# Completion signalling of the transposed-activation DMA ring in the FFN output stage (SP, GPSIMD, TensorE)

A Trainium2 kernel in raw Bass, reviewed for correctness before it was run.

## The reference

~~~python
import numpy as np
import jax
import jax.numpy as jnp
def _softmax(x, axis=-1):
    return jax.nn.softmax(x, axis=axis)
def _gelu(x):
    return jax.nn.gelu(x, approximate=True)
def _silu(x):
    return jax.nn.silu(x)
def _sigmoid(x):
    return jax.nn.sigmoid(x)
def _layernorm(x, axis=-1, eps=1e-05):
    m = jnp.mean(x, axis=axis, keepdims=True)
    v = jnp.var(x, axis=axis, keepdims=True)
    return (x - m) / jnp.sqrt(v + eps)
def _scatter_add(tgt, idx, src, axis=0):
    return tgt.at[idx].add(src)
def _segment_sum(src, seg, n):
    return jax.ops.segment_sum(src, seg, n)
kernel_name = 'mk_xattn_ffn_d1_seqx_r8_db400c'
def setup_inputs(seed: int=0):
    np.random.seed(seed)
    _w = jnp.asarray
    def _rec_inputs():
        import jax
        import jax.numpy as jnp
        _rk = jax.random.key(seed)
        x = 7.22e-05 + 1 * jax.random.normal(jax.random.fold_in(_rk, 1), (4, 256, 256), jnp.float32)
        _lenS = 256 - jax.random.randint(jax.random.fold_in(_rk, 7), (4,), 0, max(1, 256 // 4) + 1, jnp.int32)
        _lenS2 = 256 - jax.random.randint(jax.random.fold_in(_rk, 8), (4,), 0, max(1, 256 // 4) + 1, jnp.int32)
        _ctx_1024P = jax.random.normal(jax.random.fold_in(_rk, 11), (4, 16, 128), jnp.float32)
        _ctx_1024c = jax.random.dirichlet(jax.random.fold_in(_rk, 511), 0.3 * jnp.ones((16,), jnp.float32), (4, 256))
        _ctx_1024t = jnp.einsum('bsk,bkd->bsd', _ctx_1024c, _ctx_1024P)
        _ctx_1024t = _ctx_1024t * jax.lax.rsqrt(jnp.mean(jnp.square(_ctx_1024t)) + 1e-12) * 0.953939
        ctx_1024 = 2.81802e-05 + 1.00001 * (_ctx_1024t + 0.3 * jax.random.normal(jax.random.fold_in(_rk, 611), (4, 256, 128), jnp.float32))
        return (x, ctx_1024)
    x, ctx_1024 = _rec_inputs()
    def _L0_xattn_setup():
        import jax, jax.numpy as jnp
        import numpy as np
        key = jax.random.key(seed)
        ks = jax.random.split(key, 6)
        B, L, N, C, D = (8, 64, 256, 128, 128)
        return {'teacher_logits': jax.random.normal(ks[0], (B, L, N), dtype=jnp.float32), 'teacher_features': jax.random.normal(ks[1], (B, N, C), dtype=jnp.float32), 'Wq': jax.random.normal(ks[2], (D, C), dtype=jnp.float32) * (1.0 / np.sqrt(C)), 'bq': jnp.zeros((D,), dtype=jnp.float32), 'Wk': jax.random.normal(ks[3], (D, C), dtype=jnp.float32) * (1.0 / np.sqrt(C)), 'bk': jnp.zeros((D,), dtype=jnp.float32)}
    _L0_xattn_all = _L0_xattn_setup()
    _L0_xattn_in = {k: v for k, v in _L0_xattn_all.items() if k in ('Wq', 'bq', 'Wk', 'bk')}
    del _L0_xattn_all
    def _L0_ffn_setup():
        import jax, jax.numpy as jnp
        import numpy as np
        D_MODEL = 256
        HIDDEN = 4 * D_MODEL
        B, S = (2, 512)
        def bit_linear(x, w, b):
            gamma_x = jnp.clip(jnp.max(jnp.abs(x), axis=-1, keepdims=True), 1e-05, None)
            scale_x = 127.0 / gamma_x
            x_dq = jnp.clip(jnp.round(x * scale_x), -128.0, 127.0) / scale_x
            x_ste = x + jax.lax.stop_gradient(x_dq - x)
            gamma_w = jnp.clip(jnp.mean(jnp.abs(w)), 1e-05, None)
            w_dq = jnp.clip(jnp.round(w / gamma_w), -1.0, 1.0) * gamma_w
            w_ste = w + jax.lax.stop_gradient(w_dq - w)
            return jnp.einsum('bsd,hd->bsh', x_ste, w_ste) + b
        key = jax.random.key(seed)
        ks = jax.random.split(key, 7)
        std = 0.02
        return {'x': jax.random.normal(ks[0], (B, S, D_MODEL), dtype=jnp.float32), 'gate_w': jax.random.normal(ks[1], (HIDDEN, D_MODEL), dtype=jnp.float32) * std, 'gate_b': jnp.zeros((HIDDEN,), dtype=jnp.float32), 'val_w': jax.random.normal(ks[2], (HIDDEN, D_MODEL), dtype=jnp.float32) * std, 'val_b': jnp.zeros((HIDDEN,), dtype=jnp.float32), 'out_w': jax.random.normal(ks[3], (D_MODEL, HIDDEN), dtype=jnp.float32) * std, 'out_b': jnp.zeros((D_MODEL,), dtype=jnp.float32)}
    _L0_ffn_all = _L0_ffn_setup()
    _L0_ffn_in = {k: v for k, v in _L0_ffn_all.items() if k in ('gate_w', 'gate_b', 'val_w', 'val_b', 'out_w', 'out_b')}
    del _L0_ffn_all
    return {'x': x, 'ctx_1024': ctx_1024, 'L0_xattn_Wq': _L0_xattn_in['Wq'], 'L0_xattn_bq': _L0_xattn_in['bq'], 'L0_xattn_Wk': _L0_xattn_in['Wk'], 'L0_xattn_bk': _L0_xattn_in['bk'], 'L0_ffn_gate_w': _L0_ffn_in['gate_w'], 'L0_ffn_gate_b': _L0_ffn_in['gate_b'], 'L0_ffn_val_w': _L0_ffn_in['val_w'], 'L0_ffn_val_b': _L0_ffn_in['val_b'], 'L0_ffn_out_w': _L0_ffn_in['out_w'], 'L0_ffn_out_b': _L0_ffn_in['out_b']}
def reference(x, ctx_1024, L0_xattn_Wq, L0_xattn_bq, L0_xattn_Wk, L0_xattn_bk, L0_ffn_gate_w, L0_ffn_gate_b, L0_ffn_val_w, L0_ffn_val_b, L0_ffn_out_w, L0_ffn_out_b):
    import jax
    import jax.numpy as jnp
    def _L0_xattn_ref(teacher_logits, teacher_features, Wq, bq, Wk, bk):
        import jax, jax.numpy as jnp
        import numpy as np
        query = jnp.einsum('bnc,dc->bnd', teacher_features, Wq) + bq
        key = jnp.einsum('bnc,dc->bnd', teacher_features, Wk) + bk
        energy = jnp.einsum('bnd,bmd->bnm', query, key)
        attention = jax.nn.softmax(energy, axis=-1)
        x_m = jnp.einsum('bln,bmn->blm', teacher_logits, attention)
        return x_m
    def _L0_ffn_ref(x, gate_w, gate_b, val_w, val_b, out_w, out_b):
        import jax, jax.numpy as jnp
        import numpy as np
        D_MODEL = 256
        HIDDEN = 4 * D_MODEL
        B, S = (2, 512)
        def bit_linear(x, w, b):
            gamma_x = jnp.clip(jnp.max(jnp.abs(x), axis=-1, keepdims=True), 1e-05, None)
            scale_x = 127.0 / gamma_x
            x_dq = jnp.clip(jnp.round(x * scale_x), -128.0, 127.0) / scale_x
            x_ste = x + jax.lax.stop_gradient(x_dq - x)
            gamma_w = jnp.clip(jnp.mean(jnp.abs(w)), 1e-05, None)
            w_dq = jnp.clip(jnp.round(w / gamma_w), -1.0, 1.0) * gamma_w
            w_ste = w + jax.lax.stop_gradient(w_dq - w)
            return jnp.einsum('bsd,hd->bsh', x_ste, w_ste) + b
        gate = jax.nn.silu(bit_linear(x, gate_w, gate_b))
        val = bit_linear(x, val_w, val_b)
        return bit_linear(gate * val, out_w, out_b)
    x = x + _L0_xattn_ref(_layernorm(x, axis=-1), ctx_1024, L0_xattn_Wq, L0_xattn_bq, L0_xattn_Wk, L0_xattn_bk)
    x = x + _L0_ffn_ref(_layernorm(x, axis=-1), L0_ffn_gate_w, L0_ffn_gate_b, L0_ffn_val_w, L0_ffn_val_b, L0_ffn_out_w, L0_ffn_out_b)
    return x
_drawn_inputs = setup_inputs
def setup_inputs(seed=0):
    import zlib
    import numpy as np
    out = dict(_drawn_inputs(seed))
    spreads = {'L0_xattn_bq': (0.0, 0.1),
     'L0_xattn_bk': (0.0, 2.0),
     'L0_ffn_gate_b': (0.0, 0.8),
     'L0_ffn_val_b': (0.0, 0.8),
     'L0_ffn_out_b': (0.0, 0.339)}
    factors = {'L0_ffn_gate_w': 6.306, 'L0_ffn_val_w': 5.962, 'L0_ffn_out_w': 5.443}
    for name, (base, spread) in spreads.items():
        noise = np.random.default_rng([zlib.crc32(name.encode()), seed]).standard_normal(out[name].shape)
        drawn = base * np.exp(spread * noise) if base else spread * noise
        out[name] = jnp.asarray(drawn.astype(out[name].dtype))
    for name, factor in factors.items():
        out[name] = (out[name] * factor).astype(out[name].dtype)
    return out
~~~

## The kernel before

This version failed with a semaphore race:

~~~text
SemaphoreRace: PE (I-911) waits for semaphore $171 pT_out >= 16, which can be met by SP (I-77) (incremented it to 16) and also by SP (I-79) (incremented it to 32): on hardware the wait may pass after either.
~~~

~~~python
from contextlib import ExitStack
import concourse.bass as bass
from concourse import mybir
ALU = mybir.AluOpType
ACT = mybir.ActivationFunctionType
AX = mybir.AxisListType
F32 = mybir.dt.float32
BF16 = mybir.dt.bfloat16
P = 128
MAGIC = 12582912.0
QMAX = 127.0
LN_EPS = 1e-5
GAMMA_MIN = 1e-5
def xattn_ffn(nc, x_tok, x_T, ctx_T, wqk, bqk, w_gate, w_val, w_out, b_hidden, b_out, out):
    T, D = x_tok.shape[1], x_tok.shape[2]
    B, NK, S = x_T.shape[1], x_T.shape[2], x_T.shape[3]
    DH = wqk.shape[2]
    HID = w_gate.shape[2]
    TB = T // B
    KD = D // P
    KH = HID // P
    HC = HID // 2
    NCH = 2 * HID // HC
    NPART = 3
    KB = NPART * NPART
    WN = KD * HID
    assert D == S == 256 and HC == 512 and NCH == 4 and KH * D == WN
    RING = 3
    WARM = 8
    LAG_T, LAG_O = 2, 3
    ctx = ExitStack()
    with ctx:
        def sb(name, shape, dt=F32):
            return ctx.enter_context(nc.sbuf_tensor(name, shape, dt))
        def sem(name):
            return ctx.enter_context(nc.semaphore(name))
        xt_sb = sb("xt_sb", [P, B, NK, S])
        x_sb = sb("x_sb", [P, T, D])
        ctx_sb = sb("ctx_sb", [P, B * S])
        wqk_sb = sb("wqk_sb", [P, 2, DH])
        bqk_sb = sb("bqk_sb", [P, 2])
        w_sb = [sb(f"w{n}_sb", [P, WN]) for n in ("gate", "val", "out")]
        w_clip = sb("w_clip", [P, WN], BF16)
        w_ter = [sb(f"w{n}_ter", [P, WN], BF16) for n in ("gate", "val", "out")]
        abs_junk = sb("abs_junk", [P, WN], BF16)
        bh_sb = sb("bh_sb", [NCH, HC])
        bh_rest = sb("bh_rest", [NCH, HC])
        bh_part = sb("bh_part", [NCH, NPART, HC], BF16)
        bias_rows = sb("bias_rows", [P, HC], BF16)
        bo_sb = sb("bo_sb", [P, D])
        ident = sb("ident", [P, P])
        ident16 = sb("ident16", [P, P], BF16)
        ones = sb("ones", [P, P])
        magic = sb("magic", [P, 1])
        qT = sb("qT", [P, B * S])
        kT = sb("kT", [P, B * S])
        prob = sb("prob", [P, B, TB, S])
        attT = sb("attT", [P, B, NK, S])
        nmax = sb("nmax", [P, B, TB])
        psumr = sb("psumr", [P, B, TB])
        prec = sb("prec", [P, B, TB])
        st1 = sb("st1", [P, T, 6])
        mv1 = sb("mv1", [P, T, 2])
        ve1 = sb("ve1", [P, T])
        rstd1 = sb("rstd1", [P, T])
        nm1 = sb("nm1", [P, T])
        nmr1 = sb("nmr1", [P, T])
        mhalf = sb("mhalf", [P, T])
        xc = sb("xc", [P, T, D])
        x2 = sb("x2", [P, T, D])
        x2b = sb("x2b", [P, T, D])
        st2 = sb("st2", [P, T, 6])
        mv2 = sb("mv2", [P, T, 2])
        ve2 = sb("ve2", [P, T])
        nm2 = sb("nm2", [P, T])
        rstd2 = sb("rstd2", [P, T])
        h = sb("h", [P, T, D])
        hq = sb("hq", [P, T, D], BF16)
        hmax = sb("hmax", [P, T])
        gam = sb("gam", [P, T])
        rgam = sb("rgam", [P, T])
        qs = sb("qs", [P, T])
        s_gv = sb("s_gv", [P, T, 2])
        r_gv = sb("r_gv", [P, T, NCH])
        r_rest = sb("r_rest", [P, T, NCH, NPART])
        r_cols = sb("r_cols", [P, T, P], BF16)
        hT = sb("hT", [P, T, KD + 1, P], BF16)
        asum = sb("asum", [P, 3])
        gw = sb("gw", [P, 3])
        rgw = sb("rgw", [P, 3])
        wdq = sb("wdq", [P, 3])
        wdi = sb("wdi", [P, NCH])
        warm = sb("warm", [P, HC], BF16)
        sil = sb("sil", [P, RING, HID])
        prod = sb("prod", [P, RING, HID])
        pq = sb("pq", [P, RING, HID], BF16)
        pT = sb("pT", [P, RING, HID], BF16)
        pmax = sb("pmax", [P, T])
        pgam = sb("pgam", [P, T])
        prg = sb("prg", [P, T])
        pqs = sb("pqs", [P, T])
        s_o = sb("s_o", [P, T])
        res = sb("res", [P, T, D])
        psG = ctx.enter_context(nc.psum_tensor("psG", [P, HID], F32))
        psV = ctx.enter_context(nc.psum_tensor("psV", [P, HID], F32))
        psT = ctx.enter_context(nc.psum_tensor("psT", [P, 2, HID], BF16))
        psO = ctx.enter_context(nc.psum_tensor("psO", [P, 2 * D], F32))
        psH = ctx.enter_context(nc.psum_tensor("psH", [P, 2 * D], F32))
        halves = [psG[:, 0:HC], psG[:, HC:HID], psV[:, 0:HC], psV[:, HC:HID]]
        ps_att = [psO[:], halves[3], psO[:], halves[3]]
        ps_y = [halves[0], halves[1], halves[2], psO[:]]
        ps_e = [psT[:, i, :].bitcast(F32) for i in range(2)]
        ps_hT = [psH[:, 192 * i:192 * (i + 1)].bitcast(BF16) for i in range(2)]
        ps_ws = psH[:, 400:403]
        l_wqk = sem("l_wqk")
        l_ctx = [sem(f"l_ctx{i}") for i in range(2)]
        l_w = [sem(f"l_w{n}") for n in ("gate", "val", "out")]
        l_x = [sem(f"l_x{i}") for i in range(2)]
        l_xt = [sem(f"l_xt{i}") for i in range(2)]
        l_bh, l_bo, l_rows = sem("l_bh"), sem("l_bo"), sem("l_rows")
        stored = sem("stored")
        cz, c_id, c_ones, c_magic, c_half = sem("cz"), sem("c_id"), sem("c_ones"), sem("c_magic"), sem("c_half")
        c_rows0, c_rcols, c_warm = sem("c_rows0"), sem("c_rcols"), sem("c_warm")
        bh_step = sem("bh_step")
        proj_done, proj_out = sem("proj_done"), sem("proj_out")
        e_done, max_done, exp_done, prec_done, norm_done = (sem(n) for n in (
            "e_done", "max_done", "exp_done", "prec_done", "norm_done"))
        attT_ps, attT_out, y_done, x2_done = (sem(n) for n in ("attT_ps", "attT_out", "y_done", "x2_done"))
        st1_done, mv1_done, rstd1_step, xc_done = (sem(n) for n in (
            "st1_done", "mv1_done", "rstd1_step", "xc_done"))
        st2_done, mv2_done, rstd2_step, h_done, hmax_done = (sem(n) for n in (
            "st2_done", "mv2_done", "rstd2_step", "h_done", "hmax_done"))
        gam_done, rgam_done, scales_done, hq_step, hq_done = (sem(n) for n in (
            "gam_done", "rgam_done", "scales_done", "hq_step", "hq_done"))
        qs_done = sem("qs_done")
        r_step, r_gv_done, x2b_done = sem("r_step"), sem("r_gv_done"), sem("x2b_done")
        hT_ps, hT_out = sem("hT_ps"), sem("hT_out")
        abs_done, wsum_done, gw_step, gw_done = (sem(n) for n in ("abs_done", "wsum_done", "gw_step", "gw_done"))
        round_done, clip_done, ter_done = sem("round_done"), sem("clip_done"), sem("ter_done")
        gate_done, val_done, sil_done, prod_done = (sem(n) for n in (
            "gate_done", "val_done", "sil_done", "prod_done"))
        pmax_done, pgam_step, pqs_done, pround_done, pq_done = (sem(n) for n in (
            "pmax_done", "pgam_step", "pqs_done", "pround_done", "pq_done"))
        pT_ps, pT_out, o_done, so_done, res_done = (sem(n) for n in (
            "pT_ps", "pT_out", "o_done", "so_done", "res_done"))
        out_t = out.rearrange("(t p) d -> p t d", p=P)
        block = ctx.enter_context(nc.Block())
        @block.sync
        def _(sp):
            hb = B // 2
            sp.dma_start(wqk_sb[:], wqk).then_inc(l_wqk, 16)
            sp.dma_start(ctx_sb[:, 0:hb * S], ctx_T[:, 0:hb * S]).then_inc(l_ctx[0], 16)
            sp.dma_start(bqk_sb[:], bqk).then_inc(l_wqk, 16)
            sp.dma_start(ctx_sb[:, hb * S:], ctx_T[:, hb * S:]).then_inc(l_ctx[1], 16)
            sp.dma_start(x_sb[:, 0:T // 2, :], x_tok[:, 0:T // 2, :]).then_inc(l_x[0], 16)
            sp.dma_start(x_sb[:, T // 2:, :], x_tok[:, T // 2:, :]).then_inc(l_x[1], 16)
            sp.dma_start(w_sb[0][:], w_gate.rearrange("p k h -> p (k h)")).then_inc(l_w[0], 16)
            sp.dma_start(xt_sb[:, 0:hb], x_T[:, 0:hb]).then_inc(l_xt[0], 16)
            sp.dma_start(bh_sb[:], b_hidden).then_inc(l_bh, 16)
            sp.dma_start(w_sb[1][:], w_val.rearrange("p k h -> p (k h)")).then_inc(l_w[1], 16)
            sp.dma_start(xt_sb[:, hb:], x_T[:, hb:]).then_inc(l_xt[1], 16)
            sp.dma_start(w_sb[2][:], w_out.rearrange("p k d -> p (k d)")).then_inc(l_w[2], 16)
            sp.dma_start(bo_sb[:], b_out.partition_broadcast(P)).then_inc(l_bo, 16)
            sp.wait_ge(bh_step, 5)
            sp.wait_ge(c_rows0, 1)
            for r in range(KB):
                sp.dma_start(bias_rows[r:r + 97:32, :], bh_part[:, r % NPART, :]).then_inc(l_rows, 16)
            for t in range(T + 2):
                if t < T:
                    sp.wait_ge(pq_done, t + 1)
                    if t >= RING:
                        sp.wait_ge(o_done, t - RING + 1)
                    sp.dma_start_transpose(pT[:, t % RING, :].rearrange("p (k m) -> p k m", m=P), pq[:, t % RING, :]).then_inc(pT_out, 16)
                if t >= 2:
                    sp.wait_ge(res_done, t - 1)
                    sp.dma_start(out_t[:, t - 2, :], res[:, t - 2, :]).then_inc(stored, 16)
            sp.wait_ge(stored, 16 * T)
        @block.gpsimd
        def _(pool):
            nc.gpsimd.memset(ident[:], 0.0).then_inc(cz, 1)
            nc.gpsimd.memset(mhalf[:], -0.5).then_inc(c_half, 1)
            pool.wait_ge(cz, 1)
            nc.gpsimd.affine_select(out=ident[:], in_=ident[:], compare_op=ALU.not_equal, fill=1.0, base=0,
                                    pattern=[[-1, P]], channel_multiplier=1).then_inc(c_id, 1)
            pool.wait_ge(c_id, 1)
            nc.gpsimd.tensor_copy(ident16[:], ident[:]).then_inc(c_id, 1)
            nc.gpsimd.memset(bias_rows[:], 0.0).then_inc(c_rows0, 1)
            nc.gpsimd.memset(r_cols[:], 0.0).then_inc(c_rcols, 1)
            def same(dst, src):
                return nc.gpsimd.tensor_scalar(dst, src, 1.0, 0.0, ALU.mult, ALU.add)
            def bias_parts():
                pool.wait_ge(l_bh, 16)
                same(bh_part[:, 0, :], bh_sb[:]).then_inc(bh_step, 1)
                pool.wait_ge(bh_step, 1)
                nc.gpsimd.tensor_tensor(bh_rest[:], bh_sb[:], bh_part[:, 0, :], ALU.subtract).then_inc(bh_step, 1)
                pool.wait_ge(bh_step, 2)
                same(bh_part[:, 1, :], bh_rest[:]).then_inc(bh_step, 1)
                pool.wait_ge(bh_step, 3)
                nc.gpsimd.tensor_tensor(bh_sb[:], bh_rest[:], bh_part[:, 1, :], ALU.subtract).then_inc(bh_step, 1)
                pool.wait_ge(bh_step, 4)
                same(bh_part[:, 2, :], bh_sb[:]).then_inc(bh_step, 1)
            def ln1(g):
                a, b = g * T // 2, (g + 1) * T // 2
                pool.wait_ge(mv1_done, b)
                nc.gpsimd.tensor_scalar(ve1[:, a:b], mv1[:, a:b, 1], LN_EPS, 1.0, ALU.add,
                                        ALU.mult).then_inc(rstd1_step, 1)
                nc.gpsimd.tensor_scalar(nm1[:, a:b], mv1[:, a:b, 0], -1.0, 0.0, ALU.mult,
                                        ALU.add).then_inc(rstd1_step, 1)
                pool.wait_ge(rstd1_step, 4 * g + 2)
                nc.gpsimd.tensor_tensor(rstd1[:, a:b], ve1[:, a:b], mhalf[:, a:b],
                                        ALU.pow).then_inc(rstd1_step, 1)
                pool.wait_ge(rstd1_step, 4 * g + 3)
                nc.gpsimd.tensor_tensor(nmr1[:, a:b], nm1[:, a:b], rstd1[:, a:b],
                                        ALU.mult).then_inc(rstd1_step, 1)
            def normalise(b):
                pool.wait_ge(prec_done, b + 1)
                for m in range(TB):
                    nc.gpsimd.tensor_scalar(prob[:, b, m, :], prob[:, b, m, :], prec[:, b, m:m + 1], 1.0,
                                            ALU.mult, ALU.mult).then_inc(norm_done, 1)
            def ln2(b):
                a, e = b * TB, (b + 1) * TB
                pool.wait_ge(mv2_done, e)
                nc.gpsimd.tensor_scalar(ve2[:, a:e], mv2[:, a:e, 1], LN_EPS, 1.0, ALU.add,
                                        ALU.mult).then_inc(rstd2_step, 1)
                nc.gpsimd.tensor_scalar(nm2[:, a:e], mv2[:, a:e, 0], -1.0, 0.0, ALU.mult,
                                        ALU.add).then_inc(rstd2_step, 1)
                pool.wait_ge(rstd2_step, 3 * b + 2)
                nc.gpsimd.tensor_tensor(rstd2[:, a:e], ve2[:, a:e], mhalf[:, a:e],
                                        ALU.pow).then_inc(rstd2_step, 1)
                pool.wait_ge(rstd2_step, 3 * b + 3)
                for t in range(a, e):
                    nc.gpsimd.tensor_scalar(h[:, t, :], x2[:, t, :], nm2[:, t:t + 1], rstd2[:, t:t + 1],
                                            ALU.add, ALU.mult).then_inc(h_done, 1)
            def quant(b):
                a, e = b * TB, (b + 1) * TB
                for t in range(a, e):
                    pool.wait_ge(hq_step, t + 1)
                    nc.gpsimd.tensor_scalar(hq[:, t, :], h[:, t, :], -MAGIC, 1.0, ALU.add,
                                            ALU.mult).then_inc(hq_done, 1)
                pool.wait_ge(r_gv_done, b + 1)
                cols = r_cols[:, a:e, :].rearrange("p t (q c) -> p t q c", c=32)
                whole = r_gv[:, a:e, :].unsqueeze(3).to_broadcast([P, TB, NCH, NPART])
                rest = r_rest[:, a:e]
                part = [cols[:, :, :, NPART * i:NPART * (i + 1)] for i in range(NPART)]
                same(part[0], whole).then_inc(r_step, 1)
                pool.wait_ge(r_step, 5 * b + 1)
                nc.gpsimd.tensor_tensor(rest, whole, part[0], ALU.subtract).then_inc(r_step, 1)
                pool.wait_ge(r_step, 5 * b + 2)
                same(part[1], rest).then_inc(r_step, 1)
                pool.wait_ge(r_step, 5 * b + 3)
                nc.gpsimd.tensor_tensor(rest, rest, part[1], ALU.subtract).then_inc(r_step, 1)
                pool.wait_ge(r_step, 5 * b + 4)
                same(part[2], rest).then_inc(r_step, 1)
            ln1(0)
            normalise(0)
            ln1(1)
            normalise(1)
            normalise(2)
            bias_parts()
            normalise(3)
            pool.wait_ge(c_rcols, 1)
            for b in range(B):
                ln2(b)
                quant(b)
            pool.wait_ge(l_bo, 16)
            for t in range(T):
                nc.gpsimd.tensor_tensor(x2b[:, t, :], x2[:, t, :], bo_sb[:], ALU.add).then_inc(x2b_done, 1)
                pool.wait_ge(pround_done, t + 1)
                if t >= RING:
                    pool.wait_ge(pT_out, 16*(t - RING + 1))
                nc.gpsimd.tensor_scalar(pq[:, t % RING, :], prod[:, t % RING, :], -MAGIC, 1.0, ALU.add,
                                        ALU.mult).then_inc(pq_done, 1)
        @block.vector
        def _(dve):
            nc.vector.memset(warm[:], 1.0).then_inc(c_warm, 1)
            nc.vector.memset(ones[:], 1.0).then_inc(c_ones, 1)
            nc.vector.memset(magic[:], MAGIC).then_inc(c_magic, 1)
            def stats1(g):
                dve.wait_ge(l_x[g], 16)
                a, b = g * T // 2, (g + 1) * T // 2
                for t in range(a, b):
                    nc.vector.bn_stats(st1[:, t, :], x_sb[:, t, :]).then_inc(st1_done, 1)
                for t in range(a, b):
                    dve.wait_ge(st1_done, t + 1)
                    nc.vector.bn_aggr(mv1[:, t, :], st1[:, t, :]).then_inc(mv1_done, 1)
            def row_max(b):
                dve.wait_ge(e_done, b + 1)
                nc.vector.tensor_reduce(nmax[:, b, :], ps_e[b % 2].rearrange("p (m n) -> p m n", m=TB),
                                        AX.X, ALU.max, negate=True).then_inc(max_done, 1)
            def invert_sum(b):
                dve.wait_ge(exp_done, TB * (b + 1))
                nc.vector.reciprocal(prec[:, b, :], psumr[:, b, :]).then_inc(prec_done, 1)
            def add_x(b):
                dve.wait_ge(y_done, b + 1)
                for i in range(TB):
                    t = b * TB + i
                    dve.wait_ge(xc_done, t + 1)
                    nc.vector.scalar_tensor_tensor(x2[:, t, :], ps_y[b][:, i * D:(i + 1) * D],
                                                   rstd1[:, t:t + 1], xc[:, t, :], ALU.mult,
                                                   ALU.add).then_inc(x2_done, 1)
                for t in range(b * TB, (b + 1) * TB):
                    dve.wait_ge(x2_done, t + 1)
                    nc.vector.bn_stats(st2[:, t, :], x2[:, t, :]).then_inc(st2_done, 1)
                for t in range(b * TB, (b + 1) * TB):
                    dve.wait_ge(st2_done, t + 1)
                    nc.vector.bn_aggr(mv2[:, t, :], st2[:, t, :]).then_inc(mv2_done, 1)
            def scales_a(b):
                a, e = b * TB, (b + 1) * TB
                dve.wait_ge(h_done, e)
                nc.vector.tensor_reduce(hmax[:, a:e], h[:, a:e, :], AX.X, ALU.max,
                                        apply_absolute_value=True).then_inc(hmax_done, 1)
                dve.wait_ge(hmax_done, b + 1)
                nc.vector.tensor_scalar(gam[:, a:e], hmax[:, a:e], GAMMA_MIN, None, ALU.max).then_inc(gam_done, 1)
                dve.wait_ge(gam_done, b + 1)
                nc.vector.reciprocal(rgam[:, a:e], gam[:, a:e]).then_inc(rgam_done, 1)
                dve.wait_ge(rgam_done, b + 1)
                nc.vector.tensor_scalar(qs[:, a:e], rgam[:, a:e], QMAX, None, ALU.mult).then_inc(qs_done, 1)
                dve.wait_ge(qs_done, b + 1)
                for t in range(a, e):
                    nc.vector.tensor_scalar(h[:, t, :], h[:, t, :], qs[:, t:t + 1], MAGIC, ALU.mult,
                                            ALU.add).then_inc(hq_step, 1)
            def scales_b(b):
                a, e = b * TB, (b + 1) * TB
                dve.wait_ge(gw_done, 2)
                nc.vector.tensor_tensor(r_gv[:, a:e, :], rgam[:, a:e].unsqueeze(2).to_broadcast([P, TB, NCH]),
                                        wdi[:].unsqueeze(1).to_broadcast([P, TB, NCH]),
                                        ALU.mult).then_inc(r_gv_done, 1)
                nc.vector.tensor_tensor(s_gv[:, a:e, :], gam[:, a:e].unsqueeze(2).to_broadcast([P, TB, 2]),
                                        wdq[:, 0:2].unsqueeze(1).to_broadcast([P, TB, 2]),
                                        ALU.mult).then_inc(scales_done, 1)
            def weight_scale(w):
                dve.wait_ge(wsum_done, w + 1)
                nc.vector.tensor_scalar(gw[:, w:w + 1], ps_ws[:, w:w + 1], 1.0 / (P * WN), GAMMA_MIN,
                                        ALU.mult, ALU.max).then_inc(gw_step, 1)
                dve.wait_ge(gw_step, 2 * w + 1)
                nc.vector.reciprocal(rgw[:, w:w + 1], gw[:, w:w + 1]).then_inc(gw_step, 1)
                nc.vector.tensor_scalar(wdq[:, w:w + 1], gw[:, w:w + 1], 1.0 / QMAX, None, ALU.mult)
                dve.wait_ge(gw_step, 2 * w + 2)
                if w < 2:
                    nc.vector.tensor_scalar(wdi[:, 2 * w:2 * w + 2], rgw[:, w:w + 1].to_broadcast([P, 2]), QMAX,
                                            None, ALU.mult).then_inc(gw_done, 1)
            def ternary(w):
                dve.wait_ge(round_done, w + 1)
                if w:
                    dve.wait_ge(ter_done, w)
                nc.vector.tensor_scalar(w_clip[:], w_sb[w][:], MAGIC, 1.0, ALU.subtract,
                                        ALU.min).then_inc(clip_done, 1)
                dve.wait_ge(clip_done, w + 1)
                nc.vector.tensor_scalar(w_ter[w][:], w_clip[:], -1.0, None, ALU.max).then_inc(ter_done, 1)
            stats1(0)
            row_max(0)
            row_max(1)
            stats1(1)
            invert_sum(0)
            row_max(2)
            invert_sum(1)
            row_max(3)
            weight_scale(0)
            invert_sum(2)
            ternary(0)
            add_x(0)
            invert_sum(3)
            scales_a(0)
            add_x(1)
            weight_scale(1)
            scales_b(0)
            ternary(1)
            add_x(2)
            scales_a(1)
            scales_b(1)
            add_x(3)
            weight_scale(2)
            scales_a(2)
            scales_b(2)
            scales_a(3)
            scales_b(3)
            ternary(2)
            def finish(t):
                dve.wait_ge(o_done, t + 1)
                dve.wait_ge(x2b_done, t + 1)
                dve.wait_ge(so_done, t + 1)
                nc.vector.scalar_tensor_tensor(res[:, t, :], psO[:, (t % 2) * D:(t % 2 + 1) * D],
                                               s_o[:, t:t + 1], x2b[:, t, :], ALU.mult,
                                               ALU.add).then_inc(res_done, 1)
            for t in range(T + LAG_O):
                if t < T:
                    r = t % RING
                    dve.wait_ge(sil_done, t + 1)
                    dve.wait_ge(val_done, t + 1)
                    if t >= RING:
                        dve.wait_ge(pq_done, t - RING + 1)
                    nc.vector.tensor_tensor(prod[:, r, :], psV[:], sil[:, r, :],
                                            ALU.mult).then_inc(prod_done, 1)
                    dve.wait_ge(prod_done, t + 1)
                    nc.vector.tensor_reduce(pmax[:, t:t + 1], prod[:, r, :], AX.X, ALU.max,
                                            apply_absolute_value=True).then_inc(pmax_done, 1)
                    dve.wait_ge(pmax_done, t + 1)
                    nc.vector.tensor_scalar(pgam[:, t:t + 1], pmax[:, t:t + 1], s_gv[:, t, 1:2], GAMMA_MIN,
                                            ALU.mult, ALU.max).then_inc(pgam_step, 1)
                    dve.wait_ge(pgam_step, 2 * t + 1)
                    nc.vector.reciprocal(prg[:, t:t + 1], pgam[:, t:t + 1]).then_inc(pgam_step, 1)
                    nc.vector.tensor_scalar(s_o[:, t:t + 1], pgam[:, t:t + 1], wdq[:, 2:3], None,
                                            ALU.mult).then_inc(so_done, 1)
                    dve.wait_ge(pgam_step, 2 * t + 2)
                    nc.vector.tensor_scalar(pqs[:, t:t + 1], prg[:, t:t + 1], s_gv[:, t, 1:2], QMAX,
                                            ALU.mult, ALU.mult).then_inc(pqs_done, 1)
                if t >= LAG_O:
                    finish(t - LAG_O)
        @block.scalar
        def _(act):
            def project_out(i):
                act.wait_ge(proj_done, i + 1)
                dst = (qT, kT)[i % 2]
                nc.scalar.activation(dst[:, (i // 2) * HC:(i // 2 + 1) * HC], halves[i], ACT.Identity,
                                     bias=bqk_sb[:, i % 2:i % 2 + 1]).then_inc(proj_out, 1)
            def exps(b):
                act.wait_ge(max_done, b + 1)
                for m in range(TB):
                    nc.scalar.activation(prob[:, b, m, :], ps_e[b % 2][:, m * S:(m + 1) * S], ACT.Exp,
                                         bias=nmax[:, b, m:m + 1],
                                         accum_out=psumr[:, b, m:m + 1]).then_inc(exp_done, 1)
            def abs_sum(w):
                act.wait_ge(l_w[w], 16)
                if w:
                    act.wait_ge(abs_done, w)
                nc.scalar.activation(abs_junk[:], w_sb[w][:], ACT.Abs,
                                     accum_out=asum[:, w:w + 1]).then_inc(abs_done, 1)
            def add_magic(w):
                act.wait_ge(gw_step, 2 * w + 2)
                act.wait_ge(c_magic, 1)
                nc.scalar.activation(w_sb[w][:], w_sb[w][:], ACT.Identity, bias=magic[:],
                                     scale=rgw[:, w:w + 1]).then_inc(round_done, 1)
            def attT_copy(b):
                act.wait_ge(attT_ps, b + 1)
                nc.scalar.copy(attT[:, b].rearrange("p k m -> p (k m)"), ps_att[b]).then_inc(attT_out, 1)
            def centre(g):
                act.wait_ge(rstd1_step, 4 * g + 4)
                for t in range(g * T // 2, (g + 1) * T // 2):
                    nc.scalar.activation(xc[:, t, :], x_sb[:, t, :], ACT.Identity,
                                         bias=nmr1[:, t:t + 1]).then_inc(xc_done, 1)
            act.wait_ge(l_wqk, 32)
            for i in range(4):
                project_out(i)
            exps(0)
            exps(1)
            centre(0)
            exps(2)
            attT_copy(0)
            abs_sum(0)
            exps(3)
            attT_copy(1)
            attT_copy(2)
            add_magic(0)
            attT_copy(3)
            centre(1)
            abs_sum(1)
            add_magic(1)
            def hT_copy(t):
                act.wait_ge(hT_ps, t + 1)
                nc.scalar.copy(hT[:, t].rearrange("p k m -> p (k m)"), ps_hT[t % 2]).then_inc(hT_out, 1)
            hT_copy(0)
            hT_copy(1)
            abs_sum(2)
            add_magic(2)
            for t in range(T + LAG_T):
                if t < T:
                    r = t % RING
                    act.wait_ge(gate_done, t + 1)
                    if t >= RING:
                        act.wait_ge(prod_done, t - RING + 1)
                    nc.scalar.activation(sil[:, r, :], psG[:], ACT.Silu,
                                         scale=s_gv[:, t, 0:1]).then_inc(sil_done, 1)
                if 1 <= t <= T:
                    u = t - 1
                    act.wait_ge(pqs_done, u + 1)
                    nc.scalar.activation(prod[:, u % RING, :], prod[:, u % RING, :], ACT.Identity,
                                         bias=magic[:], scale=pqs[:, u:u + 1]).then_inc(pround_done, 1)
                if t + 2 < T:
                    hT_copy(t + 2)
        @block.tensor
        def _(pe):
            pe.wait_ge(c_warm, 1)
            for _ in range(WARM):
                nc.tensor.matmul(ps_e[0], warm[:, 0:P], warm[:], start=True, stop=True)
            def project(i):
                pe.wait_ge(l_ctx[i // 2], 16)
                nc.tensor.matmul(halves[i], wqk_sb[:, i % 2, :], ctx_sb[:, (i // 2) * HC:(i // 2 + 1) * HC],
                                 start=True, stop=True).then_inc(proj_done, 1)
            def energy(b):
                pe.wait_ge(proj_out, 2 * (b // 2) + 2)
                if b >= 2:
                    pe.wait_ge(exp_done, TB * (b - 1))
                for m in range(TB):
                    mm = nc.tensor.matmul(ps_e[b % 2][:, m * S:(m + 1) * S],
                                          qT[:, b * S + m * P:b * S + (m + 1) * P], kT[:, b * S:(b + 1) * S],
                                          start=True, stop=True)
                mm.then_inc(e_done, 1)
            def att_transpose(b):
                pe.wait_ge(c_id, 2)
                if b >= 2:
                    pe.wait_ge(attT_out, b - 1)
                elif b == 1:
                    pe.wait_ge(proj_out, 4)
                pe.wait_ge(norm_done, TB * (b + 1))
                for k in range(NK):
                    for m in range(TB):
                        mm = nc.tensor.transpose(ps_att[b][:, k * S + m * P:k * S + (m + 1) * P],
                                                 prob[:, b, m, k * P:(k + 1) * P], ident[:])
                mm.then_inc(attT_ps, 1)
            def apply_att(b):
                pe.wait_ge(attT_out, b + 1)
                pe.wait_ge(l_xt[b // 2], 16)
                for i in range(TB):
                    for k in range(NK):
                        mm = nc.tensor.matmul(ps_y[b][:, i * D:(i + 1) * D],
                                              xt_sb[:, b, k, i * P:(i + 1) * P], attT[:, b, k, :],
                                              start=(k == 0), stop=(k == NK - 1))
                mm.then_inc(y_done, 1)
            def weight_sum(w):
                pe.wait_ge(c_ones, 1)
                pe.wait_ge(abs_done, w + 1)
                if w:
                    pe.wait_ge(gw_step, 2 * w - 1)
                nc.tensor.matmul(ps_ws[:, w:w + 1], ones[:], asum[:, w:w + 1], start=True,
                                 stop=True).then_inc(wsum_done, 1)
            def h_transpose(t):
                pe.wait_ge(hq_done, t + 1)
                pe.wait_ge(r_step, 5 * (t // TB + 1))
                if t:
                    pe.wait_ge(hT_out, t)
                for k in range(KD):
                    nc.tensor.transpose(ps_hT[t % 2][:, k * P:(k + 1) * P], hq[:, t, k * P:(k + 1) * P],
                                        ident16[:])
                nc.tensor.transpose(ps_hT[t % 2][:, KD * P:(KD + 1) * P], r_cols[:, t, :],
                                    ident16[:]).then_inc(hT_ps, 1)
            pe.wait_ge(l_wqk, 32)
            project(0)
            project(1)
            project(2)
            energy(0)
            project(3)
            energy(1)
            energy(2)
            att_transpose(0)
            energy(3)
            att_transpose(1)
            apply_att(0)
            weight_sum(0)
            att_transpose(2)
            apply_att(1)
            att_transpose(3)
            apply_att(2)
            apply_att(3)
            weight_sum(1)
            pe.wait_ge(gw_step, 3)
            h_transpose(0)
            h_transpose(1)
            def hidden(t, ps, w, done):
                for c in range(2):
                    g = 2 * w + c
                    nc.tensor.matmul(ps[:, c * HC:(c + 1) * HC], hT[32 * g:32 * g + KB, t, KD, :],
                                     bias_rows[32 * g:32 * g + KB, :], start=True, stop=False,
                                     tile_position=(32 * g, 0))
                for k in range(KD):
                    for c in range(2):
                        mm = nc.tensor.matmul(ps[:, c * HC:(c + 1) * HC], hT[:, t, k, :],
                                              w_ter[w][:, k * HID + c * HC:k * HID + (c + 1) * HC],
                                              start=False, stop=(k == KD - 1))
                mm.then_inc(done, 1)
            for t in range(T + LAG_O):
                if t < T:
                    pe.wait_ge(hT_out, t + 1)
                    if t == 0:
                        pe.wait_ge(l_rows, 16 * KB)
                        pe.wait_ge(x2_done, T)
                        pe.wait_ge(ter_done, 1)
                    else:
                        pe.wait_ge(sil_done, t)
                    hidden(t, psG, 0, gate_done)
                    if t == 0:
                        pe.wait_ge(ter_done, 2)
                    else:
                        pe.wait_ge(prod_done, t)
                    hidden(t, psV, 1, val_done)
                if t == 0:
                    pe.wait_ge(hT_out, 2)
                    weight_sum(2)
                    pe.wait_ge(gw_step, 5)
                if t + 2 < T:
                    h_transpose(t + 2)
                if t >= LAG_O:
                    u = t - LAG_O
                    pe.wait_ge(pT_out, 16 * (u + 1))
                    if u == 0:
                        pe.wait_ge(ter_done, 3)
                    if u:
                        pe.wait_ge(res_done, u)
                    for k in range(KH):
                        mm = nc.tensor.matmul(psO[:, (u % 2) * D:(u % 2 + 1) * D],
                                              pT[:, u % RING, k * P:(k + 1) * P],
                                              w_ter[2][:, k * D:(k + 1) * D], start=(k == 0),
                                              stop=(k == KH - 1))
                    mm.then_inc(o_done, 1)
def kernel(x, ctx_1024, L0_xattn_Wq, L0_xattn_bq, L0_xattn_Wk, L0_xattn_bk, L0_ffn_gate_w, L0_ffn_gate_b,
           L0_ffn_val_w, L0_ffn_val_b, L0_ffn_out_w, L0_ffn_out_b):
    import numpy as np
    import concourse.bacc as bacc
    from concourse import mybir as mb
    from concourse.bass_utils import run_bass_kernel_spmd
    x, c = np.asarray(x), np.asarray(ctx_1024)
    B, S, D = x.shape
    C = c.shape[2]
    def rows_to_partitions(a):
        return a.reshape(-1, 128, a.shape[-1]).transpose(1, 0, 2)
    laid = {
        "x_tok": rows_to_partitions(x.reshape(B * S, D)),
        "x_T": x.transpose(2, 0, 1).reshape(D // 128, 128, B, S).transpose(1, 2, 0, 3),
        "ctx_T": c.transpose(2, 0, 1).reshape(C, B * S),
        "wqk": np.stack([np.asarray(L0_xattn_Wq).T, np.asarray(L0_xattn_Wk).T], axis=1),
        "bqk": np.stack([np.asarray(L0_xattn_bq), np.asarray(L0_xattn_bk)], axis=1),
        "w_gate": rows_to_partitions(np.asarray(L0_ffn_gate_w).T),
        "w_val": rows_to_partitions(np.asarray(L0_ffn_val_w).T),
        "w_out": rows_to_partitions(np.asarray(L0_ffn_out_w).T),
        "b_hidden": np.concatenate([np.asarray(L0_ffn_gate_b), np.asarray(L0_ffn_val_b)]).reshape(4, -1),
        "b_out": np.asarray(L0_ffn_out_b),
    }
    nc = bacc.Bacc("TRN2", target_bir_lowering=False, num_devices=1)
    arrays, args = {}, []
    for name, a in laid.items():
        arrays[f"in_{name}"] = np.ascontiguousarray(a)
        args.append(nc.dram_tensor(f"in_{name}", a.shape, mb.dt.from_np(a.dtype), kind="ExternalInput").ap())
    out = nc.dram_tensor("out_x", (B * S, D), mb.dt.from_np(x.dtype), kind="ExternalOutput").ap()
    xattn_ffn(nc, *args, out)
    r = run_bass_kernel_spmd(nc, [arrays], core_ids=[0])
    return r.results[0]["out_x"].reshape(B, S, D)
~~~

## The change

The FFN's quantised product tile `pq` is transposed into `pT` by a DMA issued from SP, and TensorE uses `pT` as the stationary operand of the output matmul. Several of these transposes may be in flight together, and all of them counted on one semaphore. The change gives each of the T tiles its own semaphore, `pT_out[t]`, raised once by 16. The two consumers, the output matmul on TensorE and the `pq` ring reuse on GPSIMD, now wait for exactly the tile they need.

~~~diff
--- before.py
+++ after.py
@@ -140,10 +140,11 @@
         gate_done, val_done, sil_done, prod_done = (sem(n) for n in (
             "gate_done", "val_done", "sil_done", "prod_done"))
         pmax_done, pgam_step, pqs_done, pround_done, pq_done = (sem(n) for n in (
             "pmax_done", "pgam_step", "pqs_done", "pround_done", "pq_done"))
-        pT_ps, pT_out, o_done, so_done, res_done = (sem(n) for n in (
-            "pT_ps", "pT_out", "o_done", "so_done", "res_done"))
+        pT_ps, o_done, so_done, res_done = (sem(n) for n in (
+            "pT_ps", "o_done", "so_done", "res_done"))
+        pT_out = [sem(f"pT_out{t}") for t in range(T)]
         out_t = out.rearrange("(t p) d -> p t d", p=P)
         block = ctx.enter_context(nc.Block())
         @block.sync
         def _(sp):
@@ -169,9 +170,9 @@
                 if t < T:
                     sp.wait_ge(pq_done, t + 1)
                     if t >= RING:
                         sp.wait_ge(o_done, t - RING + 1)
-                    sp.dma_start_transpose(pT[:, t % RING, :].rearrange("p (k m) -> p k m", m=P), pq[:, t % RING, :]).then_inc(pT_out, 16)
+                    sp.dma_start_transpose(pT[:, t % RING, :].rearrange("p (k m) -> p k m", m=P), pq[:, t % RING, :]).then_inc(pT_out[t], 16)
                 if t >= 2:
                     sp.wait_ge(res_done, t - 1)
                     sp.dma_start(out_t[:, t - 2, :], res[:, t - 2, :]).then_inc(stored, 16)
             sp.wait_ge(stored, 16 * T)
@@ -266,9 +267,9 @@
             for t in range(T):
                 nc.gpsimd.tensor_tensor(x2b[:, t, :], x2[:, t, :], bo_sb[:], ALU.add).then_inc(x2b_done, 1)
                 pool.wait_ge(pround_done, t + 1)
                 if t >= RING:
-                    pool.wait_ge(pT_out, 16*(t - RING + 1))
+                    pool.wait_ge(pT_out[t - RING], 16)
                 nc.gpsimd.tensor_scalar(pq[:, t % RING, :], prod[:, t % RING, :], -MAGIC, 1.0, ALU.add,
                                         ALU.mult).then_inc(pq_done, 1)
         @block.vector
         def _(dve):
@@ -589,9 +590,9 @@
                 if t + 2 < T:
                     h_transpose(t + 2)
                 if t >= LAG_O:
                     u = t - LAG_O
-                    pe.wait_ge(pT_out, 16 * (u + 1))
+                    pe.wait_ge(pT_out[u], 16)
                     if u == 0:
                         pe.wait_ge(ter_done, 3)
                     if u:
                         pe.wait_ge(res_done, u)
~~~

## The check

The check is the build for the chip, then a run in the instruction-level simulator with its race detector on. The run must end, and the outputs must be finite and agree with the reference within bounds. The ways it can end:

A. it passes
B. a data race: two accesses to the same memory (SBUF, PSUM or DRAM) that nothing orders, a PSUM bank conflict among them
C. a semaphore race: a wait that different increments can meet, or an increment or clear that is not ordered with a wait and can change what the wait sees
D. deadlock or hang: instructions wait on each other for ever, whether the build finds the cycle, the simulator stops, or the run times out
E. NaN or inf turns up in an output or on the way
F. wrong values: finite, but they differ from the reference by more than the check allows
G. a read of memory that was never written or still holds another tile's data, or an access out of bounds
H. the build refuses the kernel: no space, an operand or instruction that the hardware rules do not allow, or a check of the builder such as low-precision accumulation
I. the chip stops the program with an error

## The review, before the run

Sizes: T = 8, B = 4, TB = 2, KD = 2, KH = 8, RING = 3, LAG_O = 3.

**The reported semaphore.** Each `pT_out[t]` has one producer, `.then_inc(pT_out[t], 16)`, and is waited on only for 16. TensorE waits `pe.wait_ge(pT_out[u], 16)` for u = 0..7. GPSIMD waits `pool.wait_ge(pT_out[t - RING], 16)` for tiles 0..4. No second increment can meet either wait. This is the one-semaphore-per-in-flight-DMA rule of the Trainium skill's "DMA: Bandwidth & Descriptors". No use of the old scalar name is left.

**Other semaphores raised by several DMAs.** `l_wqk` is waited on at 32, which is 2 × 16. `l_rows` is waited on at 16·KB = 144, nine DMAs. `stored` is waited on at 16·T = 128, eight DMAs. Each wait is for the full total, so no partial count can satisfy it. The engine-side counters are raised by one in-order engine each.

**Semaphore budget.** There are 74 single semaphores plus 8, so 82 in all. The old message put `pT_out` at $171 as the 72nd allocated, so the last lands near $181, under 256.

**`pT` ring.** DMA t writes slot t%3 after `sp.wait_ge(o_done, t - RING + 1)`. The matmul of t−3 had itself waited on `pT_out[t-3]`. Both write-after-read and write-after-write are therefore closed through TensorE.

**`pq` ring.** SP reads after `pq_done >= t+1`. GPSIMD overwrites the slot only after `pT_out[t-3]` reaches 16, when that DMA has finished reading.

**`prod` and `sil` rings.** DVE rewrites `prod` after `pq_done >= t-2`. ACT rounds in place after `pqs_done`. ACT rewrites `sil` after `prod_done >= t-2`. All are safe.

**Deadlock.** SP at trip t issues transpose t, then waits `res_done >= t-1`, which is `finish(t-2)`. That runs in DVE trip t+1 and needs `o_done >= t-1`, from TensorE trip t+1. TensorE trip t+1 needs hidden(t+1), `sil_done >= t+1`, `prod_done >= t+1` and `pT_out[t-2]`. SP has already issued that transpose. DVE trip t+1 needs `pq_done >= t-1`, also earlier. Nothing in the chain needs transpose t+1. At the tail, SP trip 9 waits `res_done >= 8`, reached by `finish(7)` in DVE trip 10, inside `range(T + LAG_O)`.

**PSUM banks.** `psO` is one bank in two halves. Matmul u waits `res_done >= u`, so DVE has finished reading the other half, and the `start=True` clear hits no open group. `psG` is guarded by `sil_done` and `psV` by `prod_done`. `psH` is shared by the transposes and `ps_ws`; `hT_out`, `gw_step >= 3` and `gw_step >= 5` separate them. `x2_done >= T` protects the `ps_y` regions before hidden(0).

**Un-signalled write.** `wdq[:, 2:3]` carries no increment. Its reader, the `s_o` instruction, is on the same engine, after waits on later DVE completions such as `pgam_step`. That is ordered if DVE completes in order.

**Crossbar hazard.** All transposes issue from SP, so there is one transposing stream, which the same skill page allows. The data is 2-byte, the partition count is 128 and the destination is SBUF.

**Least trusted place.** The layout of `dma_start_transpose` with a `[128, 8, 128]` output has not yet been confirmed by a value check. The matmul needs out[p, k, m] = in[m, 128k + p], because `w_out` is laid as h = 128k + p. Block-by-block transposition gives that; an interleaved order would give finite wrong values. The earlier run built and executed at least two of these DMAs, so shape and dtype are accepted.

**Numerics.** `pq` holds integers up to 127 in magnitude, exact in bf16. Output sums stay below 127 × 1024, exact in fp32. The change does not touch the arithmetic.

Chances: A 77%, B 6%, C 4%, D 2%, E 1%, F 7%, G 1%, H 1%, I 1%.

Forecast: A

## The result

The version passed the check.

## Why

The earlier run decides the main point. With one `pT_out`, TensorE's wait for 16 could be met by the DMA that brought the counter to 16 or by the one that brought it to 32. SP can issue transposes 0, 1 and 2 before its first `sp.wait_ge(res_done, t - 1)`, which stands at the end of trip 2, so several increments could be in flight together. The Trainium skill's "DMA: Bandwidth & Descriptors" gives the reason: a DMA's engines finish independently, so one DMA's early completions can fill another's count.

Now `.then_inc(pT_out[t], 16)` is the only producer of each semaphore. `pe.wait_ge(pT_out[u], 16)` and `pool.wait_ge(pT_out[t - RING], 16)` ask for its full count. This version passed with no other change, so the shared counter explains the reported race.

**The `pT` ring.** SP writes slot t % 3 after `sp.wait_ge(o_done, t - RING + 1)`. That count means the matmul on tile t−3 has read the slot, and that matmul had waited on its own transpose.

**The `pq` ring.** SP reads after `sp.wait_ge(pq_done, t + 1)`. GPSIMD rewrites a slot only after the transpose three tiles back has finished. For t = 3..7 those are tiles 0..4, all of which SP issues.

**Counters that several DMAs still share.** `l_wqk` (32), `l_rows` (144) and `stored` (128) are waited on only at their totals. No smaller set of their increments reaches those numbers, and the detector accepted them.

**No cycle.** SP's trip t ends by waiting for `finish(t-2)`. That needs the output matmul of tile t−2, whose transpose SP issued two trips before. The `prod` rewrite in DVE trip t+1 needs `pq_done` of t−1, hence GPSIMD's work on tile t−2. For t ≥ 5 that work waits for transpose t−5, also issued already.

**PSUM.** Both halves of `psO` lie in one bank. `pe.wait_ge(res_done, u)` keeps the next matmul out until DVE has read the previous result.

**Layout.** The output matmul needs column block k of `pq` transposed into block k of `pT`, to match `w_ter[2][:, k * D:(k + 1) * D]`. The value check passed, so the simulator's transpose has that order.

Small slips that would have broken it (not run):
- Keeping `16 * (u + 1)` with `pT_out[u]` would ask for 32 at u = 1, while that semaphore only reaches 16. TensorE would wait for ever.
- Making GPSIMD wait on `pT_out[t]` would close a cycle. That wait stands before the `tensor_scalar` that raises `pq_done`, and SP's `pq_done` wait stands before transpose t. Each would wait for the other.
- Dropping the GPSIMD wait would leave the `pq` rewrite for tile 7 unordered with transpose 4, which reads the same slot. For tiles 3..6 the order would still follow through TensorE's wait on `pT_out[t - RING]`, the later `gate_done`, and ACT's rounding of tile t, which comes after its wait on that `gate_done`.

The evidence does not settle whether fewer semaphores, such as one per ring slot with growing counts, would pass. It gives neither the numerical margin nor the running time. The earlier run named one race only, so it does not show whether the old GPSIMD wait would also have been reported.

## On a chip

The simulator pass does not show the DMA transpose on silicon; the skill's DMA page warns of corruption when two transposing streams overlap, but by the code all DMA transposes here issue from SP and the kernel makes no remote writes. The unsignalled `wdq[:, 2:3]` write is read on the same engine only after other DVE instructions, and "VectorE: DVE Perf Modes" reports that one intervening DVE op removed the stale read. No chip run is shown.

## The review in hindsight

The forecast was right. The deciding step was "Each `pT_out[t]` has one producer", followed by matching both consumers to a count of 16 and checking the other multi-DMA semaphores against their totals. That closed the reported race and the likeliest sibling of it.

The least trusted place was well chosen: the block order of `dma_start_transpose` could not be read from the code alone, and only the value check closed it.

There is one small gap. The deadlock trace dismissed `pq_done >= t-1` as "also earlier" without following it into GPSIMD, where one of the changed waits sits. Following it gives a wait on transpose t−5, which SP has already issued, so the conclusion stands.

The remark on `wdq[:, 2:3]` rested on "if DVE completes in order". The waits on later DVE completions between `weight_scale(2)` and the first `s_o`, such as the one on `pgam_step`, were the firm ground, visible in the code.

## What to carry to other kernels

When several DMAs in flight raise one semaphore, a wait for less than the full total does not say which of them landed. Give each in-flight DMA its own semaphore, or wait only for the total. When splitting a counter, rewrite every consumer's threshold together with its index, and check that each index waited on is issued before the waiter can block the issuer.
